# A change to a kernel

A Trainium2 kernel in raw Bass. Each change is traced through the code before it is run; then its result is given, and at the end why.

## The inputs

From the reference program:

~~~python
kernel_name = 'mk_prb_d1_jaxref_r4_e77f19'
_drawn_inputs = setup_inputs
def setup_inputs(seed: int=0):
    np.random.seed(seed)
    _w = jnp.asarray
    def _L0_attn_setup():
        import jax, jax.numpy as jnp
        import numpy as np
        EMBED_DIM = 256
        NUM_HEADS = 16
        HEAD_DIM = EMBED_DIM // NUM_HEADS
        B, T = (2, 512)
        key = jax.random.key(seed)
        kx, kqkv, kout = jax.random.split(key, 3)
        x = jax.random.normal(kx, (B, T, EMBED_DIM), dtype=jnp.float32)
        bound = 1.0 / np.sqrt(EMBED_DIM)
        w_qkv = jax.random.uniform(kqkv, (EMBED_DIM, 3 * EMBED_DIM), dtype=jnp.float32, minval=-bound, maxval=bound)
        w_out = jax.random.uniform(kout, (EMBED_DIM, EMBED_DIM), dtype=jnp.float32, minval=-bound, maxval=bound)
        return {'x': x, 'w_qkv': w_qkv, 'w_out': w_out}
    _L0_attn_in = _L0_attn_setup()
    def _L0_ffn_setup():
        import jax, jax.numpy as jnp
        import numpy as np
        B, T, D, R, E = (32, 256, 256, 64, 8)
        key = jax.random.key(seed)
        ks = jax.random.split(key, 12)
        inp = {}
        inp['x'] = jax.random.normal(ks[0], (B, T, D), dtype=jnp.float32)
        inp['base_W'] = jax.random.normal(ks[1], (D, D), dtype=jnp.float32) * (1.0 / np.sqrt(D))
        inp['base_b'] = jax.random.normal(ks[2], (D,), dtype=jnp.float32) * 0.01
        inp['disc_mu'] = jax.random.normal(ks[3], (E, D), dtype=jnp.float32) * 0.5
        inp['disc_sigma'] = jax.random.uniform(ks[4], (E, D), dtype=jnp.float32, minval=0.5, maxval=1.5)
        inp['down_W'] = jax.random.normal(ks[5], (E, D, R), dtype=jnp.float32) * (1.0 / np.sqrt(D))
        inp['down_b'] = jax.random.normal(ks[6], (E, R), dtype=jnp.float32) * 0.01
        inp['up_W'] = jax.random.normal(ks[7], (E, R, D), dtype=jnp.float32) * (1.0 / np.sqrt(R))
        inp['up_b'] = jax.random.normal(ks[8], (E, D), dtype=jnp.float32) * 0.01
        inp['conv_W'] = jax.random.normal(ks[9], (E, D, D), dtype=jnp.float32) * 0.02
        inp['conv_b'] = jax.random.normal(ks[10], (E, D), dtype=jnp.float32) * 0.01
        return inp
    _L0_ffn_in = _L0_ffn_setup()
    _d = {'L0_attn_x': _L0_attn_in['x'], 'L0_attn_w_qkv': _L0_attn_in['w_qkv'], 'L0_attn_w_out': _L0_attn_in['w_out'], 'L0_ffn_base_W': _L0_ffn_in['base_W'], 'L0_ffn_base_b': _L0_ffn_in['base_b'], 'L0_ffn_disc_mu': _L0_ffn_in['disc_mu'], 'L0_ffn_disc_sigma': _L0_ffn_in['disc_sigma'], 'L0_ffn_down_W': _L0_ffn_in['down_W'], 'L0_ffn_down_b': _L0_ffn_in['down_b'], 'L0_ffn_up_W': _L0_ffn_in['up_W'], 'L0_ffn_up_b': _L0_ffn_in['up_b'], 'L0_ffn_conv_W': _L0_ffn_in['conv_W'], 'L0_ffn_conv_b': _L0_ffn_in['conv_b']}
    _x0 = _d['L0_attn_x']
    _d['L0_attn_x'] = jax.random.normal(jax.random.fold_in(jax.random.key(seed), 1), (1, 4096, 256), dtype=_x0.dtype)
    del _x0
    return _d
def setup_inputs(seed=0):
    import zlib
    import numpy as np
    out = dict(_drawn_inputs(seed))
    spreads = {}
    factors = {'L0_attn_w_qkv': 4.749,
     'L0_attn_w_out': 4.699,
     'L0_ffn_base_b': 31.832,
     'L0_ffn_down_b': 177.226,
     'L0_ffn_up_b': 64.0,
     'L0_ffn_conv_b': 33.527}
    for name, (base, spread) in spreads.items():
        noise = np.random.default_rng([zlib.crc32(name.encode()), seed]).standard_normal(out[name].shape)
        drawn = base * np.exp(spread * noise) if base else spread * noise
        out[name] = jnp.asarray(drawn.astype(out[name].dtype))
    for name, factor in factors.items():
        out[name] = (out[name] * factor).astype(out[name].dtype)
    return out
~~~

## The kernel

This version passes the check below. Parts that the changes do not touch are left out, as marked.

~~~python
import concourse.bass as bass
from concourse import mybir
from contextlib import ExitStack
F32 = mybir.dt.float32
F16 = mybir.dt.float16
BF16 = mybir.dt.bfloat16
U32 = mybir.dt.uint32
ACT = mybir.ActivationFunctionType
ALU = mybir.AluOpType
AX = mybir.AxisListType
T = 4096
C = 256
HEADS = 16
D = C // HEADS
E = 8
R = 64
P = 128
CH = 512
NCH = T // CH
NT = CH // P
J = 4
NG = HEADS // J
NP = NG // 2
EPS = 1e-5
NEG = -3.0e38
SCALE = 0.25
DMA = 16
Q_PARTS = (0, 0, 1)
K_PARTS = (0, 1, 0)
SK = D * len(Q_PARTS)
SM = SK + 2
HALF = 64
HI = 2.0 ** 14
BOUND = 2.0 ** 9
EXPONENT = 0x7F800000
VW = D + 1
ORDER = [(qc, g) for qc in range(NCH) for g in (0, 1)] + [(qc, g) for qc in range(NCH - 1, -1, -1) for g in (2, 3)]
N_ITEMS = len(ORDER)
N_PAIRS = N_ITEMS // 2
STEPS = [NT * (qc + 1) for qc, _ in ORDER]
START = [sum(STEPS[:n]) for n in range(N_ITEMS + 1)]
N_STEPS = START[-1]
LEAD = 4
Q_SLOTS = 8
Q_LOAD = DMA * 6
Q_USE = Q_LOAD + DMA * 4
def pair_chunk(p):
    return ORDER[2 * p][0]
def plan():
    early = []
    at = [[] for _ in range(N_STEPS + 1)]
    for m, (qc, g) in enumerate(ORDER):
        units = [(m, kc, t, r) for kc in [*range(qc), None] for t in range(NT) for r in range(2)]
        first = START[m - 1] - LEAD if m else -LEAD - STEPS[0]
        steps = (START[m] - LEAD) - first
        for k, u in enumerate(units):
            s = first + k * steps // len(units)
            (early if s < 0 else at[s]).append(u)
    for p in range(N_PAIRS // 2, N_PAIRS):
        n = 2 * p + 3
        for t in range(NT):
            at[START[n] + t if n < N_ITEMS else N_STEPS].append((None, p, t, None))
    return early, at
EARLY, AT = plan()
UNITS = EARLY + [u for units in AT for u in units]
LAST_UNIT = {m: max(k for k, u in enumerate(UNITS) if u[0] == m) for m in range(N_ITEMS)}
OUT_UNIT = {(u[1], u[2]): k for k, u in enumerate(UNITS) if u[0] is None}
def wait(eng, sem, value):
    if value > 0:
        eng.wait_ge(sem, value)
class Kept:
    def __init__(self, nc, ctx):
        def sb(name, shape, dt=F32):
            return ctx.enter_context(nc.sbuf_tensor(name, shape, dt))
        self.k_low = sb("k_low", [P, HEADS // 2, T // 2], F16)
        self.q_st = sb("q_st", [P, Q_SLOTS, 2, CH], F16)
        self.v_sb = sb("v_sb", [P, T // P, HEADS, VW])
        self.w_out = sb("w_out", [P, NP, C])
        self.ident_b = sb("ident_b", [P, P], BF16)
        self.mask = sb("mask", [P, P], BF16)
        self.cexp = sb("cexp", [P, 1])
        self.k_in = [ctx.enter_context(nc.semaphore(f"k_in{c}")) for c in range(NCH)]
        self.q_in = [ctx.enter_context(nc.semaphore(f"q_in{s}")) for s in range(Q_SLOTS)]
        self.sel_in = ctx.enter_context(nc.semaphore("sel_in"))
        self.const_in = ctx.enter_context(nc.semaphore("const_in"))
        self.rest_out = [ctx.enter_context(nc.semaphore(f"rest_out{n}")) for n in range(2)]
def load_k(sp, kept, parts_d, c, into, at):
    for par in range(2):
        for r, part in enumerate(K_PARTS):
            src = parts_d[(2 + part) * C:(3 + part) * C, c * CH:(c + 1) * CH]
            row = par * HALF + r * D
            sp.dma_start(into[row:row + D, :, at:at + CH],
                         src.rearrange("(h two d) t -> two d h t", two=2, d=D)[par]).then_inc(kept.k_in[c], DMA)
def load_selectors(sp, kept, io, into):
    for par in range(2):
        row = par * HALF + SK
        sp.dma_start(into[row:row + 2, :, :].rearrange("p h t -> p (h t)"), io["selectors"])\
          .then_inc(kept.sel_in, DMA)
def load_q(sp, kept, parts_d, n):
    qc, g = ORDER[n]
    slot = n % Q_SLOTS
    for par in range(2):
        for r, part in enumerate(Q_PARTS):
            src = parts_d[part * C + g * J * D:part * C + (g + 1) * J * D, qc * CH:(qc + 1) * CH]
            row = par * HALF + r * D
            sp.dma_start(kept.q_st[row:row + D, slot, :, :],
                         src.rearrange("(h two d) t -> two d h t", two=2, d=D)[par]).then_inc(kept.q_in[slot], DMA)
def layernorm_projections(nc, io, scratch, kept):
    parts_d, rest_d = scratch
    with ExitStack() as ctx:
        def sb(name, shape, dt=F32):
            return ctx.enter_context(nc.sbuf_tensor(name, shape, dt))
        def sem(name):
            return ctx.enter_context(nc.semaphore(name))
        x_sb = sb("x_sb", [P, 3, NT, C])
        xn = sb("xn", [P, 2, NT, C])
        xnT = sb("xnT", [P, 2, T])
        wqkv = sb("wqkv", [P, 2, 3 * C])
        wbase = sb("wbase", [P, 2, C])
        ident = sb("ident", [P, P])
        ones = sb("ones", [P, P])
        ssq = sb("ssq", [P, 2])
        total = sb("total", [P, 2])
        norm = sb("norm", [P, 2])
        inverse = sb("inverse", [P, 2])
        power = sb("power", [P, 2])
        scales = sb("scales", [P, 2])
        both = sb("both", [P, 1])
        unscale = sb("unscale", [P, 1])
# ... lines 130 to 140 left out
        junk = sb("junk", [P, 2, CH], BF16)
        stage = sb("stage", [P, 4, 2, CH], F16)
        muT = sb("muT", [P, 2, E])
        sgT = sb("sgT", [P, 2, E])
# ... lines 145 to 165 left out
        tp = ctx.enter_context(nc.psum_tensor("tp", [P, 2, CH], F32))
        qk_ps = ctx.enter_context(nc.psum_tensor("qk_ps", [P, 2, CH], F32))
        vb_ps = ctx.enter_context(nc.psum_tensor("vb_ps", [P, 4, CH], F32))
# ... lines 169 to 187 left out
        lo_ready = sem("lo_ready")
        parts_out = [sem(f"parts_out{n}") for n in range(4)]
        v_psum = sem("v_psum")
        v_staged = sem("v_staged")
# ... lines 192 to 199 left out
        h_psum = sem("h_psum")
        h_ready = sem("h_ready")
        ffn_ready = sem("ffn_ready")
        ffn_added = sem("ffn_added")
        block = ctx.enter_context(nc.Block())
        def x_rows(c):
            return io["x"][c * CH:(c + 1) * CH, :].rearrange("(t p) n -> p t n", p=P)
        def x_slot(load):
            return load % 3, DMA * (load // 3 + 1)
        @block.sync
        def _(sp):
            def load_x(load):
                slot, done = x_slot(load)
                if load >= 3:
                    earlier = load - 3
                    if earlier < NCH:
                        sp.wait_ge(xn_ready, earlier + 1)
                    else:
                        sp.wait_ge(kept.rest_out[earlier % 2], DMA * ((earlier - NCH) // 2 + 1))
                wait(sp, x_in[slot], done - DMA)
                sp.dma_start(x_sb[:, slot, :, :], x_rows(load % NCH)).then_inc(x_in[slot], DMA)
            def load_expert():
                sp.wait_ge(index_ready, 1)
                expert = sp.value_load(index[0:1, 0:1], min_val=0, max_val=E - 1)
                sp.dma_start(wdown[:, :, :].rearrange("p a b -> p (a b)"),
                             io["down_W"][bass.ds(expert * P, P), :]).then_inc(expert_in, DMA)
                sp.dma_start(bdown[:, :], io["down_b"][bass.ds(expert * R, R), :]).then_inc(expert_in, DMA)
                sp.dma_start(wup[:, :, :].rearrange("p a b -> p (a b)"),
                             io["up_W"][bass.ds(expert * P, P), :]).then_inc(expert_in, DMA)
                sp.dma_start(wconv[:, :, :].rearrange("p a b -> p (a b)"),
                             io["conv_W"][bass.ds(expert * P, P), :]).then_inc(expert_in, DMA)
                sp.dma_start(brow[R:R + 1, :], io["conv_b"][bass.ds(expert, 1), :]).then_inc(expert_in, DMA)
            for c in range(3):
                load_x(c)
            for c in range(NCH):
                if c + 3 < NCH:
                    load_x(c + 3)
                for u in range(4):
                    if c == NCH - 1 and u == 0:
                        load_expert()
                        load_x(NCH)
                        load_x(NCH + 1)
                    sp.wait_ge(lo_ready, c * 4 + u + 1)
                    sp.dma_start(
                        parts_d[(u // 2) * 2 * C:(u // 2 + 1) * 2 * C, c * CH:(c + 1) * CH]
                        .rearrange("(s n) t -> n s t", s=2)[(u % 2) * P:(u % 2 + 1) * P],
                        stage[:, u, :, :]).then_inc(parts_out[u], DMA)
            sp.dma_start(kept.ident_b[:, :], io["identity_b"]).then_inc(kept.const_in, DMA)
            sp.dma_start(kept.mask[:, :], io["mask"]).then_inc(kept.const_in, DMA)
            sp.dma_start(kept.w_out[:, :, :], io["w_out"].rearrange("(g p) n -> p g n", p=P))\
              .then_inc(kept.const_in, DMA)
            load_selectors(sp, kept, io, kept.k_low)
            load_x(NCH + 2)
            for u in range(4):
                sp.wait_ge(parts_out[u], DMA * NCH)
            load_k(sp, kept, parts_d, 0, kept.k_low, 0)
            for n in range(Q_SLOTS):
                load_q(sp, kept, parts_d, n)
            for c in range(NCH):
                sp.wait_ge(ffn_added, c * NT + NT)
                sp.dma_start(rest_d[c * CH:(c + 1) * CH, :].rearrange("(t p) n -> p t n", p=P),
                             x_sb[:, x_slot(NCH + c)[0], :, :]).then_inc(kept.rest_out[c % 2], DMA)
                if c + 3 < NCH:
                    load_x(NCH + c + 3)
                if c in (1, 2, 3):
                    load_k(sp, kept, parts_d, c, kept.k_low, c * CH)
        @block.scalar
        def _(act):
            act.dma_start(wqkv[:, :, :], io["w_qkv"].rearrange("(a p) n -> p a n", p=P)).then_inc(wq_in, DMA)
            act.dma_start(ident[:, :], io["identity"]).then_inc(w_in, DMA)
            act.dma_start(wbase[:, :, :], io["base_W"].rearrange("(a p) n -> p a n", p=P)).then_inc(w_in, DMA)
            act.dma_start(muT[:, :, :], io["disc_mu"].rearrange("(a p) n -> p a n", p=P)).then_inc(w_in, DMA)
            act.dma_start(sgT[:, :, :], io["disc_sigma"].rearrange("(a p) n -> p a n", p=P)).then_inc(w_in, DMA)
            act.wait_ge(set_up, 1)
            act.dma_start(bbase[R:R + 1, :], io["base_b"]).then_inc(w_in, DMA)
            act.wait_ge(wq_in, DMA)
            for n in range(2):
                nc.scalar.activation(junk[:, :, 0:C], wqkv[:, :, n * C:(n + 1) * C], ACT.Square,
                                     accum_out=ssq[:, n:n + 1]).then_inc(ssq_ready, 1)
                act.wait_ge(ssq_ready, n + 1)
            def root(c):
                act.wait_ge(var_ready, c + 1)
                nc.scalar.activation(std[:, :], var[:, :], ACT.Sqrt).then_inc(std_ready, 1)
            def take_transposed(c):
                for h in range(2):
                    act.wait_ge(tp_ready, c * 2 + h + 1)
                    nc.scalar.activation(xnT[:, h, c * CH:(c + 1) * CH], tp[:, h, :], ACT.Copy,
                                         accum_out=sum1[:, h, c:c + 1]).then_inc(tp_copied, 1)
                    wait(act, tp_squared, c * 2 + h - 1)
                    nc.scalar.activation(junk[:, h, :], tp[:, h, :], ACT.Square,
                                         accum_out=sum2[:, h, c:c + 1]).then_inc(tp_squared, 1)
            root(0)
            act.wait_ge(total_ready, 1)
            nc.scalar.activation(norm[:, :], total[:, :], ACT.Sqrt).then_inc(norm_ready, 1)
            root(1)
            take_transposed(0)
            for c in range(NCH):
                if c + 2 < NCH:
                    root(c + 2)
                if c + 1 < NCH:
                    take_transposed(c + 1)
                for u in range(4):
                    act.wait_ge(qk_ready, c * 4 + u + 1)
                    wait(act, parts_out[u], c * DMA)
                    nc.scalar.activation(stage[:, u, 0, :], qk_ps[:, u % 2, :], ACT.Copy).then_inc(hi_ready, 1)
                for t in range(NT):
                    act.wait_ge(v_psum, c * NT + t + 1)
                    nc.scalar.activation(kept.v_sb[:, c * NT + t, :, 0:D],
                                         vb_ps[:, t % 4, 0:C].rearrange("p (h d) -> p h d", d=D),
                                         ACT.Copy).then_inc(v_staged, 1)
        @block.gpsimd
        def _(pool):
            nc.gpsimd.memset(kept.v_sb[:, :, :, D:VW], 1.0).then_inc(v_ones, 1)
        @block.vector
        def _(dve):
            v = nc.vector
            v.memset(brow[:, :], 0.0)
            v.memset(ones[:, :], 1.0)
            v.memset(hT[R:R + 1, :, :], 1.0)
            v.memset(bbase[:, :], 0.0).then_inc(set_up, 1)
            LN_STEPS = 7
            def layernorm(c):
                step = [0]
                def link(ins):
                    step[0] += 1
                    ins.then_inc(ln_step, 1)
                    dve.wait_ge(ln_step, c * LN_STEPS + step[0])
# ... lines 327 to 351 left out
                def link(ins):
                    step[0] += 1
                    ins.then_inc(scale_step, 1)
                    dve.wait_ge(scale_step, step[0])
# ... lines 356 to 372 left out
            def link(ins):
                done[0] += 1
                ins.then_inc(loss_step, 1)
                dve.wait_ge(loss_step, done[0])
# ... lines 377 to 403 left out
            def hidden(c):
                dve.wait_ge(h_psum, c + 1)
                if c >= 2:
                    dve.wait_ge(ffn_ready, (c - 1) * NT)
                v.tensor_scalar(hT[0:R, c % 2, :], qk_ps[0:R, c % 2, :], bdown[:, 0:1], 0.0,
                                ALU.add, ALU.max).then_inc(h_ready, 1)
# ... lines 410 to 420 left out
        def _(pe):
            mm = nc.tensor.matmul
            pe.wait_ge(w_in, DMA * 5)
            def transpose(c):
                pe.wait_ge(xn_ready, c + 1)
                for h in range(2):
                    wait(pe, tp_squared, c * 2 - 1 + h)
                    for t in range(NT):
                        last = nc.tensor.transpose(tp[:, h, t * P:(t + 1) * P],
                                                   xn[:, c % 2, t, h * P:(h + 1) * P], ident[:, :])
                    last.then_inc(tp_ready, 1)
            def choose():
                pe.wait_ge(mean_ready, 1)
                terms = [(m2[:, h:h + 1], iv[:, h, :]) for h in range(2)]
                terms += [(m1[:, h:h + 1], m2iv[:, h, :]) for h in range(2)]
                terms += [(ones[:, 0:1], mmiv[:, h, :]) for h in range(2)]
                for n, (a, b) in enumerate(terms):
                    last = mm(tp[0:1, 0, 0:E], a, b, start=(n == 0), stop=(n == len(terms) - 1))
                last.then_inc(loss_ready, 1)
            pe.wait_ge(set_up, 1)
            pe.wait_ge(ssq_ready, 2)
            mm(tp[:, 0, 0:2], ones[:, :], ssq[:, :], start=True, stop=True).then_inc(ssq_sum, 1)
            pe.wait_ge(total_ready, 1)
            transpose(0)
            pe.wait_ge(w_scaled, 1)
            for c in range(NCH):
                if c + 1 < NCH:
                    transpose(c + 1)
                else:
                    choose()
                pe.wait_ge(tp_copied, c * 2 + 2)
# ... lines 452 to 457 left out
                for t in range(NT):
                    wait(pe, v_staged, c * NT + t - 3)
                    at = c * CH + t * P
                    for h in range(2):
                        last = mm(vb_ps[:, t, 0:C], xnT[:, h, at:at + P], wqkv[:, h, 2 * C:3 * C],
                                  start=(h == 0), stop=(h == 1))
                    last.then_inc(v_psum, 1)
            pe.wait_ge(expert_in, DMA * 5)
            for h in range(2):
                last = mm(tp[0:R + 1, 1, 0:C], wup[:, h, :], wconv[:, h, :], start=(h == 0), stop=(h == 1))
            last.then_inc(wuc_psum, 1)
            pe.wait_ge(v_staged, NCH * NT)
            pe.wait_ge(lo_ready, NCH * 4)
            def hidden(c):
                wait(pe, h_ready, c - 1)
                for h in range(2):
                    last = mm(qk_ps[0:R, c % 2, :], wdown[:, h, :], xnT[:, h, c * CH:(c + 1) * CH],
                              start=(h == 0), stop=(h == 1))
                last.then_inc(h_psum, 1)
            hidden(0)
            pe.wait_ge(wuc_ready, 1)
            for c in range(NCH):
                if c + 1 < NCH:
                    hidden(c + 1)
                pe.wait_ge(h_ready, c + 1)
                for t in range(NT):
                    wait(pe, ffn_added, c * NT + t - 3)
                    at = c * CH + t * P
                    for h in range(2):
                        mm(vb_ps[:, t, 0:C], xnT[:, h, at:at + P], wbase[:, h, :], start=(h == 0), stop=False)
                    mm(vb_ps[:, t, 0:C], hT[:, c % 2, t * P:(t + 1) * P], wuc[:, :],
                       start=False, stop=True).then_inc(ffn_ready, 1)
def attention(nc, io, scratch, out, kept):
    parts_d, rest_d = scratch
    with ExitStack() as ctx:
        def sb(name, shape, dt=F32):
            return ctx.enter_context(nc.sbuf_tensor(name, shape, dt))
        def sem(name):
            return ctx.enter_context(nc.semaphore(name))
        q_st, v_sb, k_in, q_in = kept.q_st, kept.v_sb, kept.k_in, kept.q_in
        w_out, ident, mask = kept.w_out, kept.ident_b, kept.mask
        k_high = sb("k_high", [P, HEADS // 2, T // 2], F16)
        probs = sb("probs", [P, 2, J, CH])
        on = sb("on", [P, NCH + 2, CH])
        o_pair = sb("o_pair", [P, CH])
        o_t = sb("o_t", [P, CH])
        l_rec = sb("l_rec", [P, CH // 32])
        rest = sb("rest", [P, 2, NT, C])
        maxes = sb("maxes", [P, NCH, 2 * 2 * NT])
        negmax = sb("negmax", [P, 2 * 2 * NT])
        mparts = sb("mparts", [P, 32], F16)
        mrows = sb("mrows", [32, 2, P], F16)
        s1 = ctx.enter_context(nc.psum_tensor("s1", [P, 4, CH], F32))
        s2 = ctx.enter_context(nc.psum_tensor("s2", [P, 3, CH], F32))
        acc = ctx.enter_context(nc.psum_tensor("acc", [P, CH], F32))
        acc_clear = sem("acc_clear")
        rest_in = [sem(f"rest_in{n}") for n in range(2)]
        s1_ready = sem("s1_ready")
        s1_read = sem("s1_read")
        split_step = sem("split_step")
        m_ready = sem("m_ready")
        s2_ready = sem("s2_ready")
        exp_done = sem("exp_done")
        mask_done = sem("mask_done")
        av_done = sem("av_done")
        acc_read = sem("acc_read")
        l_ready = sem("l_ready")
        scaled = sem("scaled")
        on_ready = sem("on_ready")
        out_done = [sem(f"out_done{n}") for n in range(2)]
        block = ctx.enter_context(nc.Block())
        def k_at(rows, par, head_pair, at, n):
            k = kept.k_low if at < T // 2 else k_high
            at %= T // 2
            return k[par * HALF:par * HALF + rows, head_pair, at:at + n]
        def q_at(rows, par, n, r, at, count):
            return q_st[par * HALF:par * HALF + rows, n % Q_SLOTS, r, at:at + count]
        def on_slot(p):
            return p if p < NCH else NCH + p % 2
        def step_at(n, pos):
            qc = ORDER[n][0]
            if pos < NT:
                return qc, pos, pos * P
            return pos // NT - 1, pos % NT, 0
        @block.sync
        def _(sp):
            for c in range(2):
                sp.wait_ge(kept.rest_out[c], DMA * NCH // 2)
            load_selectors(sp, kept, io, k_high)
            for c in range(4, NCH):
                load_k(sp, kept, parts_d, c, k_high, c * CH - T // 2)
            def load_rest(p):
                qc, slot = pair_chunk(p), p % 2
                use = (p - N_PAIRS // 2) // 2
                wait(sp, out_done[slot], use * NT * DMA)
                sp.dma_start(rest[:, slot, :, :], rest_d[qc * CH:(qc + 1) * CH, :]
                             .rearrange("(t p) n -> p t n", p=P)).then_inc(rest_in[slot], DMA)
            def store(p, t):
                at = pair_chunk(p) * CH + t * P
                sp.wait_ge(s1_read, OUT_UNIT[p, t] + 1)
                sp.dma_start(out[at:at + P, :], rest[:, p % 2, t, :]).then_inc(out_done[p % 2], DMA)
            def place_maxima(m):
                sp.wait_ge(m_ready, m + 1)
                for par in range(2):
                    for part in range(2):
                        row = par * HALF + SK + part
                        base = (part * 2 + par) * 8
                        sp.dma_start(q_st[row:row + 1, m % Q_SLOTS, :, :].rearrange("p r (t n) -> p (r t) n", t=NT),
                                     mrows[base:base + 8, m % 2, :]).then_inc(q_in[m % Q_SLOTS], DMA)
            def follow(units, k):
                for u in units:
                    if u[0] is None:
                        store(u[1], u[2])
                    elif LAST_UNIT[u[0]] == k:
                        place_maxima(u[0])
                    k += 1
                return k
            load_rest(N_PAIRS // 2)
            load_rest(N_PAIRS // 2 + 1)
            k = follow(EARLY, 0)
            for n in range(N_ITEMS):
                for pos in range(STEPS[n]):
                    k = follow(AT[START[n] + pos], k)
                    if pos == 0 and n and n + Q_SLOTS - 1 < N_ITEMS:
                        sp.wait_ge(s2_ready, START[n] * 4)
                        load_q(sp, kept, parts_d, n + Q_SLOTS - 1)
                p = (n - 3) // 2
                if n % 2 and N_PAIRS // 2 <= p and p + 2 < N_PAIRS:
                    load_rest(p + 2)
            follow(AT[N_STEPS], k)
            for n in range(2):
                sp.wait_ge(out_done[n], N_PAIRS // 4 * NT * DMA)
        @block.tensor
        def _(pe):
            mm = nc.tensor.matmul
            def maxima(k, m, kc, t, r):
                qc, g = ORDER[m]
                slot = 2 * (k % 2)
                n = P * (t + 1) if kc is None else CH
                at = (qc if kc is None else kc) * CH
                pe.wait_ge(q_in[m % Q_SLOTS], m // Q_SLOTS * Q_USE + Q_LOAD)
                pe.wait_ge(k_in[at // CH], DMA * 6)
                wait(pe, s1_read, k - 1)
                for par in range(2):
                    last = mm(s1[:, slot + par, 0:n], q_at(SK, par, m, r, t * P, P),
                              k_at(SK, par, 2 * g + r, at, n), start=True, stop=kc is not None)
                if kc is None:
                    for par in range(2):
                        last = mm(s1[:, slot + par, n - P:n], ident[:, :], mask[:, :], start=False, stop=True)
                last.then_inc(s1_ready, 1)
            def project(k, p, t):
                slot = 2 * (k % 2)
                pe.wait_ge(on_ready, p + 1)
                wait(pe, s1_read, k - 1)
                first = pair_chunk(p)
                for i, at in enumerate((on_slot(first), on_slot(p))):
                    last = mm(s1[:, slot, 0:C], on[:, at, t * P:(t + 1) * P], w_out[:, i, :],
                              start=(i == 0), stop=(i == 1))
                last.then_inc(s1_ready, 1)
            def unit(k, u):
                if u[0] is None:
                    project(k, u[1], u[2])
                else:
                    maxima(k, *u)
            def scores(n, pos, r):
                qc, g = ORDER[n]
                kc, i, q0 = step_at(n, pos)
                e = (START[n] + pos) * J + 2 * r
                wait(pe, exp_done, e - 1)
                for par in range(2):
                    mm(s2[:, (e + par) % 3, q0:CH], k_at(SM, par, 2 * g + r, kc * CH + i * P, P),
                       q_at(SM, par, n, r, q0, CH - q0), start=True, stop=True).then_inc(s2_ready, 1)
            def weigh(n, pos):
                _, g = ORDER[n]
                mu = START[n] + pos
                kc, i, q0 = step_at(n, pos)
                if pos < NT:
                    pe.wait_ge(mask_done, n * NT + pos + 1)
                else:
                    pe.wait_ge(exp_done, (mu + 1) * J)
                if pos == 0:
                    wait(pe, acc_read, n)
                for j in range(J):
                    last = mm(acc[32 * j:32 * j + VW, q0:CH], v_sb[:, kc * NT + i, g * J + j, :],
                              probs[:, mu % 2, j, q0:CH], start=(pos == 0), stop=(pos == STEPS[n] - 1),
                              tile_position=(0, 32 * j))
                last.then_inc(av_done, 1)
            pe.wait_ge(kept.const_in, DMA * 3)
            pe.wait_ge(kept.sel_in, DMA * 4)
            pe.wait_ge(acc_clear, 1)
            k = 0
            for u in EARLY:
                unit(k, u)
                k += 1
            before = None
            for n in range(N_ITEMS):
                pe.wait_ge(q_in[n % Q_SLOTS], (n // Q_SLOTS + 1) * Q_USE)
                for pos in range(STEPS[n]):
                    units = AT[START[n] + pos]
                    scores(n, pos, 0)
                    for u in units[:1]:
                        unit(k, u)
                        k += 1
                    scores(n, pos, 1)
                    if before:
                        weigh(*before)
                    before = n, pos
                    for u in units[1:]:
                        unit(k, u)
                        k += 1
            weigh(*before)
            for u in AT[N_STEPS]:
                unit(k, u)
                k += 1
        @block.scalar
        def _(act):
            scale = act.alloc_register("score_scale")
            act.reg_load(scale, kept.cexp[0:1, 0:1].bitcast(U32))
            for n in range(N_ITEMS):
                for pos in range(STEPS[n]):
                    mu = START[n] + pos
                    q0 = step_at(n, pos)[2]
                    wait(act, av_done, mu - 1)
                    for j in range(J):
                        e = mu * J + j
                        act.wait_ge(s2_ready, e + 1)
                        nc.scalar.activation(probs[:, mu % 2, j, q0:CH], s2[:, e % 3, q0:CH], ACT.Exp,
                                             scale=scale).then_inc(exp_done, 1)
        @block.gpsimd
        def _(pool):
            def normalise(n):
                pool.wait_ge(l_ready, n + 1)
                wait(pool, on_ready, n // 2)
                dst = o_pair[:, :].rearrange("p (b h d) -> p b h d", h=2, d=D)[:, :, n % 2, :]
                o = o_t[:, :].rearrange("p (b c) -> p b c", c=32)[:, :, 0:D]
                nc.gpsimd.tensor_tensor(dst, o, l_rec[:, :].unsqueeze(2).broadcast_to([P, CH // 32, D]),
                                        ALU.mult).then_inc(scaled, 1)
            for n in range(N_ITEMS):
                for i in range(NT):
                    mu = START[n] + i
                    pool.wait_ge(exp_done, (mu + 1) * J)
                    sq = probs[:, mu % 2, :, i * P:(i + 1) * P]
                    nc.gpsimd.affine_select(out=sq, in_=sq, compare_op=ALU.is_ge, fill=0.0, base=0,
                                            pattern=[[0, J], [1, P]], channel_multiplier=-1)\
                        .then_inc(mask_done, 1)
                    if i == 2 and n:
                        normalise(n - 1)
            normalise(N_ITEMS - 1)
        @block.vector
        def _(dve):
            v = nc.vector
            SPLIT_STEPS = 3
            def maxima(k, m, kc, t, r):
                slot = 2 * (k % 2)
                n = P * (t + 1) if kc is None else CH
                row = ORDER[m][0] if kc is None else kc
                dst = maxes[:, row, :].rearrange("p (par c) -> p par c", par=2)[:, :, r * NT + t]
                dve.wait_ge(s1_ready, k + 1)
                v.tensor_reduce(out=dst, in_=s1[:, slot:slot + 2, 0:n], axis=AX.X, op=ALU.max).then_inc(s1_read, 1)
            def add_projection(k, p, t):
                slot = 2 * (k % 2)
                if t == 0:
                    dve.wait_ge(rest_in[p % 2], ((p - N_PAIRS // 2) // 2 + 1) * DMA)
                dve.wait_ge(s1_ready, k + 1)
                v.tensor_tensor(rest[:, p % 2, t, :], s1[:, slot, 0:C], rest[:, p % 2, t, :], ALU.add)\
                    .then_inc(s1_read, 1)
            def split_maxima(m):
                done = [0]
                def link(ins):
                    done[0] += 1
                    ins.then_inc(split_step, 1)
                    dve.wait_ge(split_step, m * SPLIT_STEPS + done[0])
                qc = ORDER[m][0]
                dve.wait_ge(s1_read, LAST_UNIT[m] + 1)
                wait(dve, m_ready, m)
                link(v.tensor_reduce(out=negmax[:, :], in_=maxes[:, 0:qc + 1, :].rearrange("p k c -> p c k"),
                                     axis=AX.X, op=ALU.max, negate=True))
                link(v.tensor_scalar(mparts[:, 0:16], negmax[:, :], 1.0 / HI, None, ALU.mult))
                link(v.scalar_tensor_tensor(mparts[:, 16:32], mparts[:, 0:16], -HI, negmax[:, :],
                                            op0=ALU.mult, op1=ALU.add))
                assert done[0] == SPLIT_STEPS
                if m >= 2:
                    dve.wait_ge(q_in[(m - 2) % Q_SLOTS], ((m - 2) // Q_SLOTS + 1) * Q_USE)
                for b in range(4):
                    last = v.transpose(mrows[:, m % 2, 32 * b:32 * b + 32], mparts[32 * b:32 * b + 32, :])
                last.then_inc(m_ready, 1)
            def take_acc(n):
                dve.wait_ge(av_done, START[n + 1])
                wait(dve, scaled, n)
                v.transpose(o_t[:, :], acc[:, :]).then_inc(acc_read, 1)
            def invert_sums(n):
                dve.wait_ge(acc_read, n + 1)
                v.reciprocal(l_rec[:, :], o_t[:, :].rearrange("p (b c) -> p b c", c=32)[:, :, D]).then_inc(l_ready, 1)
            def put_back(p):
                dve.wait_ge(scaled, 2 * p + 2)
                if p >= NCH + 2:
                    dve.wait_ge(s1_ready, OUT_UNIT[p - 2, NT - 1] + 1)
                v.transpose(on[:, on_slot(p), :], o_pair[:, :]).then_inc(on_ready, 1)
            def follow(units, k):
                for u in units:
                    if u[0] is None:
                        add_projection(k, u[1], u[2])
                    else:
                        maxima(k, *u)
                        if LAST_UNIT[u[0]] == k:
                            split_maxima(u[0])
                    k += 1
                return k
            v.memset(acc[:, :], 0.0).then_inc(acc_clear, 1)
            k = follow(EARLY, 0)
            for n in range(N_ITEMS):
                for pos in range(STEPS[n]):
                    if n:
                        if pos == 1:
                            take_acc(n - 1)
                        if pos == 2:
                            invert_sums(n - 1)
                        if pos == 3 and n % 2 == 0:
                            put_back(n // 2 - 1)
                    k = follow(AT[START[n] + pos], k)
            take_acc(N_ITEMS - 1)
            invert_sums(N_ITEMS - 1)
            put_back(N_PAIRS - 1)
            follow(AT[N_STEPS], k)
def build(nc, io, out):
    parts_d = nc.dram_tensor("qk_parts", (4 * C, T), F16).ap()
    rest_d = nc.dram_tensor("rest_scratch", (T, C), F32).ap()
    scratch = (parts_d, rest_d)
    with ExitStack() as ctx:
        kept = Kept(nc, ctx)
        layernorm_projections(nc, io, scratch, kept)
        attention(nc, io, scratch, out, kept)
def kernel(**inputs):
    import ml_dtypes
    import numpy as np
    import concourse.bacc as bacc
    from concourse.bass_utils import run_bass_kernel_spmd
    def halves(w):
        return w.reshape(E, 2, P, -1).transpose(0, 2, 1, 3).reshape(E * P, -1)
    a = {k.replace("L0_ffn_", "").replace("L0_attn_", ""): np.asarray(v) for k, v in inputs.items()}
    up = np.concatenate([a["up_W"].transpose(0, 2, 1), a["up_b"][:, :, None]], axis=2)
    w_out = a["w_out"].reshape(NP, 2, J, D, C).transpose(0, 2, 1, 3, 4)
    selectors = np.ones((2, HEADS // 2 * T // 2), np.float16)
    selectors[0] = HI
    mask = np.zeros((P, P), ml_dtypes.bfloat16)
    mask[np.triu_indices(P, 1)] = NEG
    arrays = {
        "x": a["x"].reshape(T, C),
        "w_qkv": a["w_qkv"],
        "w_out": w_out.reshape(NP * P, C),
        "base_W": a["base_W"].T,
        "base_b": a["base_b"].reshape(1, C),
        "disc_mu": a["disc_mu"].T,
        "disc_sigma": a["disc_sigma"].T,
        "down_W": halves(a["down_W"]),
        "down_b": a["down_b"].reshape(E * R, 1),
        "up_W": halves(up),
        "conv_W": halves(a["conv_W"].transpose(0, 2, 1)),
        "conv_b": a["conv_b"],
        "identity": np.eye(P, dtype=np.float32),
        "identity_b": np.eye(P, dtype=ml_dtypes.bfloat16),
        "mask": mask,
        "selectors": selectors,
    }
    arrays = {k: np.ascontiguousarray(v) for k, v in arrays.items()}
    nc = bacc.Bacc("TRN2", target_bir_lowering=False, num_devices=1)
    io = {k: nc.dram_tensor(f"in_{k}", v.shape, mybir.dt.from_np(v.dtype), kind="ExternalInput").ap()
          for k, v in arrays.items()}
    out = nc.dram_tensor("out_0", (T, C), F32, kind="ExternalOutput").ap()
    build(nc, io, out)
    r = run_bass_kernel_spmd(nc, [{f"in_{k}": v for k, v in arrays.items()}], core_ids=[0])
    return r.results[0]["out_0"].reshape(1, T, C)
~~~

## The check

Each version is built for the chip and then run in the instruction-level simulator with its race detector on. The run must end, and the outputs must be finite and agree with the reference within bounds. A version can fail by a data race, a semaphore race, a deadlock, NaN or inf, wrong values, a read of memory that it has not written, or a refusal by the build. The simulator fills memory that was never written with NaN and refuses most reads of bytes that still belong to an earlier tile.

## Change 1, to the kernel above

~~~diff
--- before.py
+++ after.py
@@ -72,7 +72,7 @@
     def __init__(self, nc, ctx):
         def sb(name, shape, dt=F32):
             return ctx.enter_context(nc.sbuf_tensor(name, shape, dt))
-        self.k_low = sb("k_low", [P, HEADS // 2, T // 2], F16)
+        self.k_st = sb("k_st", [P, HEADS // 2, T], F16)
         self.q_st = sb("q_st", [P, Q_SLOTS, 2, CH], F16)
         self.v_sb = sb("v_sb", [P, T // P, HEADS, VW])
         self.w_out = sb("w_out", [P, NP, C])
@@ -84,17 +84,17 @@
         self.sel_in = ctx.enter_context(nc.semaphore("sel_in"))
         self.const_in = ctx.enter_context(nc.semaphore("const_in"))
         self.rest_out = [ctx.enter_context(nc.semaphore(f"rest_out{n}")) for n in range(2)]
-def load_k(sp, kept, parts_d, c, into, at):
+def load_k(sp, kept, parts_d, c):
     for par in range(2):
         for r, part in enumerate(K_PARTS):
             src = parts_d[(2 + part) * C:(3 + part) * C, c * CH:(c + 1) * CH]
             row = par * HALF + r * D
-            sp.dma_start(into[row:row + D, :, at:at + CH],
+            sp.dma_start(kept.k_st[row:row + D, :, c * CH:(c + 1) * CH],
                          src.rearrange("(h two d) t -> two d h t", two=2, d=D)[par]).then_inc(kept.k_in[c], DMA)
-def load_selectors(sp, kept, io, into):
+def load_selectors(sp, kept, io):
     for par in range(2):
         row = par * HALF + SK
-        sp.dma_start(into[row:row + 2, :, :].rearrange("p h t -> p (h t)"), io["selectors"])\
+        sp.dma_start(kept.k_st[row:row + 2, :, :].rearrange("p h t -> p (h t)"), io["selectors"])\
           .then_inc(kept.sel_in, DMA)
 def load_q(sp, kept, parts_d, n):
     qc, g = ORDER[n]
@@ -229,8 +229,16 @@
                 sp.dma_start(wconv[:, :, :].rearrange("p a b -> p (a b)"),
                              io["conv_W"][bass.ds(expert * P, P), :]).then_inc(expert_in, DMA)
                 sp.dma_start(brow[R:R + 1, :], io["conv_b"][bass.ds(expert, 1), :]).then_inc(expert_in, DMA)
+            def load_parts(c):
+                for u in range(4):
+                    sp.wait_ge(parts_out[u], DMA * (c + 1))
+                load_k(sp, kept, parts_d, c)
+                for n in range(Q_SLOTS):
+                    if ORDER[n][0] == c:
+                        load_q(sp, kept, parts_d, n)
             for c in range(3):
                 load_x(c)
+            load_selectors(sp, kept, io)
             for c in range(NCH):
                 if c + 3 < NCH:
                     load_x(c + 3)
@@ -239,30 +247,27 @@
                         load_expert()
                         load_x(NCH)
                         load_x(NCH + 1)
+                        load_x(NCH + 2)
                     sp.wait_ge(lo_ready, c * 4 + u + 1)
                     sp.dma_start(
                         parts_d[(u // 2) * 2 * C:(u // 2 + 1) * 2 * C, c * CH:(c + 1) * CH]
                         .rearrange("(s n) t -> n s t", s=2)[(u % 2) * P:(u % 2 + 1) * P],
                         stage[:, u, :, :]).then_inc(parts_out[u], DMA)
-            sp.dma_start(kept.ident_b[:, :], io["identity_b"]).then_inc(kept.const_in, DMA)
-            sp.dma_start(kept.mask[:, :], io["mask"]).then_inc(kept.const_in, DMA)
-            sp.dma_start(kept.w_out[:, :, :], io["w_out"].rearrange("(g p) n -> p g n", p=P))\
-              .then_inc(kept.const_in, DMA)
-            load_selectors(sp, kept, io, kept.k_low)
-            load_x(NCH + 2)
-            for u in range(4):
-                sp.wait_ge(parts_out[u], DMA * NCH)
-            load_k(sp, kept, parts_d, 0, kept.k_low, 0)
-            for n in range(Q_SLOTS):
-                load_q(sp, kept, parts_d, n)
+                if c == 1:
+                    sp.dma_start(kept.ident_b[:, :], io["identity_b"]).then_inc(kept.const_in, DMA)
+                    sp.dma_start(kept.mask[:, :], io["mask"]).then_inc(kept.const_in, DMA)
+                    sp.dma_start(kept.w_out[:, :, :], io["w_out"].rearrange("(g p) n -> p g n", p=P))\
+                      .then_inc(kept.const_in, DMA)
+                if c:
+                    load_parts(c - 1)
             for c in range(NCH):
                 sp.wait_ge(ffn_added, c * NT + NT)
                 sp.dma_start(rest_d[c * CH:(c + 1) * CH, :].rearrange("(t p) n -> p t n", p=P),
                              x_sb[:, x_slot(NCH + c)[0], :, :]).then_inc(kept.rest_out[c % 2], DMA)
                 if c + 3 < NCH:
                     load_x(NCH + c + 3)
-                if c in (1, 2, 3):
-                    load_k(sp, kept, parts_d, c, kept.k_low, c * CH)
+                if c == 0:
+                    load_parts(NCH - 1)
         @block.scalar
         def _(act):
             act.dma_start(wqkv[:, :, :], io["w_qkv"].rearrange("(a p) n -> p a n", p=P)).then_inc(wq_in, DMA)
@@ -496,9 +501,8 @@
             return ctx.enter_context(nc.semaphore(name))
         q_st, v_sb, k_in, q_in = kept.q_st, kept.v_sb, kept.k_in, kept.q_in
         w_out, ident, mask = kept.w_out, kept.ident_b, kept.mask
-        k_high = sb("k_high", [P, HEADS // 2, T // 2], F16)
+        on = sb("on", [P, NCH + 2, CH])
         probs = sb("probs", [P, 2, J, CH])
-        on = sb("on", [P, NCH + 2, CH])
         o_pair = sb("o_pair", [P, CH])
         o_t = sb("o_t", [P, CH])
         l_rec = sb("l_rec", [P, CH // 32])
@@ -527,9 +531,7 @@
         out_done = [sem(f"out_done{n}") for n in range(2)]
         block = ctx.enter_context(nc.Block())
         def k_at(rows, par, head_pair, at, n):
-            k = kept.k_low if at < T // 2 else k_high
-            at %= T // 2
-            return k[par * HALF:par * HALF + rows, head_pair, at:at + n]
+            return kept.k_st[par * HALF:par * HALF + rows, head_pair, at:at + n]
         def q_at(rows, par, n, r, at, count):
             return q_st[par * HALF:par * HALF + rows, n % Q_SLOTS, r, at:at + count]
         def on_slot(p):
@@ -541,11 +543,6 @@
             return pos // NT - 1, pos % NT, 0
         @block.sync
         def _(sp):
-            for c in range(2):
-                sp.wait_ge(kept.rest_out[c], DMA * NCH // 2)
-            load_selectors(sp, kept, io, k_high)
-            for c in range(4, NCH):
-                load_k(sp, kept, parts_d, c, k_high, c * CH - T // 2)
             def load_rest(p):
                 qc, slot = pair_chunk(p), p % 2
                 use = (p - N_PAIRS // 2) // 2
@@ -572,9 +569,11 @@
                         place_maxima(u[0])
                     k += 1
                 return k
+            k = follow(EARLY, 0)
+            for c in range(2):
+                sp.wait_ge(kept.rest_out[c], DMA * NCH // 2)
             load_rest(N_PAIRS // 2)
             load_rest(N_PAIRS // 2 + 1)
-            k = follow(EARLY, 0)
             for n in range(N_ITEMS):
                 for pos in range(STEPS[n]):
                     k = follow(AT[START[n] + pos], k)
@@ -643,7 +642,7 @@
                               tile_position=(0, 32 * j))
                 last.then_inc(av_done, 1)
             pe.wait_ge(kept.const_in, DMA * 3)
-            pe.wait_ge(kept.sel_in, DMA * 4)
+            pe.wait_ge(kept.sel_in, DMA * 2)
             pe.wait_ge(acc_clear, 1)
             k = 0
             for u in EARLY:
@@ -653,18 +652,14 @@
             for n in range(N_ITEMS):
                 pe.wait_ge(q_in[n % Q_SLOTS], (n // Q_SLOTS + 1) * Q_USE)
                 for pos in range(STEPS[n]):
-                    units = AT[START[n] + pos]
                     scores(n, pos, 0)
-                    for u in units[:1]:
+                    for u in AT[START[n] + pos]:
                         unit(k, u)
                         k += 1
                     scores(n, pos, 1)
                     if before:
                         weigh(*before)
                     before = n, pos
-                    for u in units[1:]:
-                        unit(k, u)
-                        k += 1
             weigh(*before)
             for u in AT[N_STEPS]:
                 unit(k, u)
@@ -749,6 +744,9 @@
                 dve.wait_ge(acc_read, n + 1)
                 v.reciprocal(l_rec[:, :], o_t[:, :].rearrange("p (b c) -> p b c", c=32)[:, :, D]).then_inc(l_ready, 1)
             def put_back(p):
+                if p == 0:
+                    for c in range(2):
+                        dve.wait_ge(kept.rest_out[c], DMA * NCH // 2)
                 dve.wait_ge(scaled, 2 * p + 2)
                 if p >= NCH + 2:
                     dve.wait_ge(s1_ready, OUT_UNIT[p - 2, NT - 1] + 1)
@@ -797,7 +795,7 @@
     a = {k.replace("L0_ffn_", "").replace("L0_attn_", ""): np.asarray(v) for k, v in inputs.items()}
     up = np.concatenate([a["up_W"].transpose(0, 2, 1), a["up_b"][:, :, None]], axis=2)
     w_out = a["w_out"].reshape(NP, 2, J, D, C).transpose(0, 2, 1, 3, 4)
-    selectors = np.ones((2, HEADS // 2 * T // 2), np.float16)
+    selectors = np.ones((2, HEADS // 2 * T), np.float16)
     selectors[0] = HI
     mask = np.zeros((P, P), ml_dtypes.bfloat16)
     mask[np.triu_indices(P, 1)] = NEG
~~~

### Trace

1. The diff, hunk by hunk.
   - `Kept`: `k_low` [P,8,2048] F16 becomes `k_st` [P,8,4096] F16.
   - `load_k` and `load_selectors` target `kept.k_st`.
   - Sync queue, projections: new `load_parts(c)`. Selectors move to the start, `load_x(NCH + 2)` to c=7, constants to c=1. `load_parts(c - 1)` runs inside the chunk loop and `load_parts(NCH - 1)` after the first rest store.
   - Attention: `k_high` goes, `on` is allocated first, and `k_at` indexes `k_st`.
   - Sync queue, attention: selector and upper-K loads go. The `rest_out` waits move behind `follow(EARLY, 0)`, ahead of `load_rest`.
   - Tensor queue: `sel_in` target 64 becomes 32. All units sit between the two `scores` calls.
   - Vector queue: `put_back(0)` waits on both `rest_out`.
   - Host: `selectors` becomes (2, 32768).

2. Space. Kept, per partition: 65536 + 16384 + 34816 (32·16·17·4) + 2048 + 256 + 256 + 4 = 119300 bytes. Projection tensors printed: 12288 + 8192 + 32768 + 6144 + 2048 + 512 + 512 + 2048 + 8192, plus some 200 small bytes, about 72900. That is about 192200. The Trainium skill puts the usable partition at about 208 KiB, 212992 bytes, leaving about 20 KiB. Undeclared in print but used: `hT` (about 4 KiB by its use) and `wdown`, `wup`, `wconv`, `brow`, `bbase`, `wuc` (about 6 KiB), plus small statistics. Roughly 10 KiB remains for declarations left out, so the total cannot be formed exactly. Attention needs 119300 + 20480 + 16384 + 2048 + 2048 + 8192 and small ones, well inside.

3. Selectors. `k_st[row:row+2,:,:]` is [2, 32768], matching `HEADS // 2 * T` = 32768. Rows are 48–49 and 112–113; `load_k` writes 0–47 and 64–111. No overlap. Two DMAs give `sel_in` 32, and PE waits `DMA * 2` = 32. Each row is exactly 65536 bytes contiguous. The Trainium skill's warning concerns rows longer than 64 KiB without a fitting divisor; 32768 elements has many divisors.

4. Does `load_parts` read `parts_d` too early? In trip c=1, stores 0 and 1 have been issued and `load_parts(0)` waits `parts_out[u]` ≥ 16. Could increments of store 1 help meet that while store 0 is incomplete, since both use one semaphore? Before refilling `stage[:, u, 0, :]` for chunk 1, ACT runs `wait(act, parts_out[u], c * DMA)`, which is 16. Store 1 itself waits `lo_ready` ≥ 4+u+1; the low half is the stage's other half, and its DVE lines are left out. As the residue of the high half it follows `hi_ready`, hence ACT's wait. On that reading store 0 has fully landed before store 1 is issued. Trip c=4: `load_parts(3)` waits 64, already reached before store 4. Last: `load_parts(7)` waits 128, all eight stores. Concurrent store c and loads of c-1 touch different 512-column ranges of `parts_d`. The question closes.

5. Which Q items load? ORDER[0..7] has chunks 0,0,1,1,2,2,3,3, so c=0 loads n=0,1 and c=3 loads n=6,7. Every slot gets six DMAs, 96 = `Q_LOAD`. Every K chunk 0..7 gets six DMAs on its own `k_in[c]`, as PE's `DMA * 6` expects. Chunks 4–7 now arrive during projections, under `k_st`, and `k_at` reads that name.

6. `load_x(10)` at c=7: slot 1, done 64, waits `xn_ready` ≥ 8 and `x_in[1]` ≥ 48. Can the sync queue block here while layernorm 7 needs something behind it? The queue has just passed `lo_ready` ≥ 28 for chunk 6. Those values need the chunk-6 QK matmuls, and PE runs `transpose(7)`, which waits `xn_ready` ≥ 8, ahead of them at c=6. The wait is already satisfied. Load 7 was issued at c=4.

7. Sync order otherwise. Constants at c=1 write kept tensors with no other user in this phase; three DMAs give 48. In the second loop c=0 stores rest, runs `load_x(11)` (waits `rest_out[0]` ≥ 16, the store just issued), then `load_parts(7)`. None of these waits depends on later sync instructions. K loads formerly at c=1..3 disappear, and their chunks are covered by step 5.

8. Reused SBUF. The removed attention block held the waits protecting `x_sb`, still being read by outgoing rest stores. Who now writes there first? `x_sb` was first in the projection stack, offsets 0–12287 after Kept. `on`, 10·512·4 = 20480 bytes, now begins there, so `probs` starts beyond `x_sb`. Only `put_back` writes `on`, and p=0 first waits both `rest_out` ≥ 64, which is four stores each. Later `put_back` calls follow in vector order, and PE reads `on` only after `on_ready`. The late `load_parts(7)` DMAs write kept tensors. That hazard is covered.

9. `load_rest` comes after the moved waits, so `rest_d` is complete before it is read. EARLY holds only items 0 and 1 (their s values run -8..-5 and -4..-1), so `follow` performs only `place_maxima(0)` and `place_maxima(1)`. Those write `q_st` from `mrows` after `m_ready`, with no link to `rest`. Vector waits `rest_in` before its first projection add, so the delay is harmless.

10. Tensor order: can all units before `scores(n,pos,1)` close a cycle? A unit needs `s1_read` ≥ k-1. At (n,1) vector runs `take_acc(n-1)` first, needing `av_done` START[n]; the last such `weigh` is issued in PE step (n,0), behind units whose vector work precedes `take_acc`. At (n,3) `put_back` needs `scaled`; the pool normalises at i=2 after the exponentials of (n,2), whose scores PE issues behind units of (n,2), and vector handles those before pos 3. For p up to 14, `project(p,t)` sits at (2p+3,t), needing `on_ready` p+1 from (2p+2,3). All point backward.

11. Score banks: r=1 has e = 4·mu+2 and waits `exp_done` e-1; bank (e+1)%3 was last used by e-2, covered. ACT waits `av_done` ≥ mu-1, meaning weighs through mu-2, issued in step mu-1. Step 0, a middle step and the tail units at N_STEPS behave alike; k increments in the same unit order on PE, vector and sync. The `s1` pair for unit k is free once unit k-2 is read.

12. Weighing. No ordering fault appears. The riskiest new access is `on` over the old `x_sb` while rest stores drain, closed by `put_back`'s `dve.wait_ge(kept.rest_out[c], DMA * NCH // 2)`. Residual doubt lies in the 32 KiB growth against unprinted declarations and in the unprinted low-half lines. The forecast is that the run completes with correct values.

Verdict before the run: it passes the check (chance of passing: 79 in 100).

### Result

The version passed the check. It also gave the right result on a Trainium2 chip.

## Why change 1 passed

A near version failed with a data race:

~~~text
RaceCondition: Single-core race (core 0)
WRITE(probs) without proper synchronization with prior op READ(x_sb) that updates rest_out1 to 64, but this WRITE only waited on rest_out1 >= 32. The prior op is SDMA packets on HWDGE queue of SP (qSPDynamicHW) engines 0,1,2,3,4,5,6,7,8,9,10,11,12,13,14,15 (#161 on engine 0).
Prior Instruction I-343 :  SP DMACopy wait:S[ffn_added]>=32 out=[dt.float32@rest_scratch_set+917504:[[256, 128], [32768, 4], [1, 256]]] in=[dt.float32@x_sb_set:[[3072, 128], [256, 4], [1, 256]]] queue=qSPDynamicHW mode=Copy oob_is_err=True cce_op=AluOpType.bypass single_packet=False ant_dge_precooked=True  update:S[rest_out1]+=16
[cut]
~~~

From that version to this one:

~~~diff
--- before.py
+++ after.py
@@ -502,6 +502,6 @@
         q_st, v_sb, k_in, q_in = kept.q_st, kept.v_sb, kept.k_in, kept.q_in
         w_out, ident, mask = kept.w_out, kept.ident_b, kept.mask
+        on = sb("on", [P, NCH + 2, CH])
         probs = sb("probs", [P, 2, J, CH])
-        on = sb("on", [P, NCH + 2, CH])
         o_pair = sb("o_pair", [P, CH])
         o_t = sb("o_t", [P, CH])
@@ -745,4 +745,7 @@
                 v.reciprocal(l_rec[:, :], o_t[:, :].rearrange("p (b c) -> p b c", c=32)[:, :, D]).then_inc(l_ready, 1)
             def put_back(p):
+                if p == 0:
+                    for c in range(2):
+                        dve.wait_ge(kept.rest_out[c], DMA * NCH // 2)
                 dve.wait_ge(scaled, 2 * p + 2)
                 if p >= NCH + 2:
~~~

The riskiest place is the SBUF that the projection phase leaves behind. `x_sb` is the first tensor declared there, 3·4·256·4 = 12288 bytes per partition, and the attention phase's first tensor takes its place while the stores from `x_sb` to `rest_d` may still be in flight. The old kernel had `k_high` first in attention; its selector and K loads came after `sp.wait_ge(kept.rest_out[c], DMA * NCH // 2)`. The change removes `k_high` and moves that wait behind `follow(EARLY, 0)`, so it would no longer guard a write of items 0 and 1 into the bytes of `x_sb`.

This version declares `on` first, 10·512·4 = 20480 bytes, which covers all of `x_sb`. Only `put_back` writes `on`, and at `p == 0` it waits both `rest_out` semaphores to 64.

In the near version `probs` stood first. The message names exactly that pair: a write of `probs` against the store reading `x_sb` that brings `rest_out1` to 64, the writer having waited only for 32. Hunk 1 moves `probs` clear of `x_sb`; hunk 2 supplies the full wait for the tensor now lying there.

The rule, from the code and message: an engine's write into reused bytes must be ordered after the completion of the DMA reading them, for example by a wait for its full count. The Trainium skill likewise takes only the full increment as completion.

The trace in hindsight. Step 8 decided it: `on` covers 20480 bytes against 12288 of `x_sb`, and `put_back` waits 64 on each `rest_out`, four stores of 16. That is the very hazard in the near version's message.

The counts hold on recount: kept tensors 119300 bytes, `sel_in` 32, `Q_LOAD` 96, six DMAs per K chunk.

Three steps rested on unprinted lines. Step 6 places the chunk-6 QK matmuls behind `transpose(7)`, but those matmuls are in lines left out; the pass shows no deadlock there. Step 2 could not total the projection tensors; the pass settles that the build found space. Step 4 inferred that the low half follows `hi_ready`; the pass shows no race reported there, though the DVE lines stay unprinted.

To carry over. When a change removes or reorders the first tensors of a later phase, work out which new tensor lands on bytes that an earlier phase's outgoing DMA still reads, and check that its first writer is ordered after that DMA's full semaphore count.
